# Cross-attention layer followed by a top-two mixture-of-experts feed-forward network

A Trainium2 kernel in raw Bass, and a series of changes to it. Each change is traced through the code, then its result is given.

The kernel runs three blocks, and inside each one explicit semaphores order the engines. The first pipelines 32 batches through projections, scores, exponentials, value sums and normalisation, and writes the normalised rows to `zf_d`. The second assigns each token to two experts, turns the assignments into slots of 57 tiles of 128 rows by one-hot matmuls, and runs each tile through gather, up-projection, Gelu, down-projection and scatter into `y_d`. The third loads the two result rows of every token, adds them with the factors in `wt` onto `x_all`, and stores the output part by part.

## The inputs

The reference program's inputs, by name, type and shape:

~~~text
x: float32 [32, 100, 256]
ctx_1024: float32 [32, 361, 256]
L0_xattn_Wq: float32 [256, 256]
L0_xattn_bq: float32 [256]
L0_xattn_Wk: float32 [256, 256]
L0_xattn_bk: float32 [256]
L0_xattn_Wv: float32 [256, 256]
L0_xattn_bv: float32 [256]
L0_xattn_gamma: float32 [256]
L0_xattn_beta: float32 [256]
L0_ffn_ln_g: float32 [256]
L0_ffn_ln_b: float32 [256]
L0_ffn_rW: float32 [256, 8]
L0_ffn_rb: float32 [8]
L0_ffn_W1: float32 [8, 256, 512]
L0_ffn_b1: float32 [8, 512]
L0_ffn_W2: float32 [8, 512, 256]
L0_ffn_b2: float32 [8, 256]
~~~

## The kernel

This version passes the check below. Parts that the changes do not touch are left out, as marked.

~~~python
import concourse.bass as bass
from concourse import mybir
from contextlib import ExitStack
FP32 = mybir.dt.float32
BF16 = mybir.dt.bfloat16
I32 = mybir.dt.int32
U32 = mybir.dt.uint32
ALU = mybir.AluOpType
ACT = mybir.ActivationFunctionType
AXIS = mybir.AxisListType
B, Q, D = 32, 100, 256
KEYS = 361
H, DH = 16, 16
E, HF = 8, 512
EPS = 1e-5
KT = 3
KPAD = KT * 128
LAST = KEYS - 2 * 128
PROD = [0, 0, 0, 1, 1, 2]
QPART = [0, 1, 2, 0, 1, 0]
ROWS = 16 * len(PROD)
MROWS = ROWS + 3
G = 4
NG = G * KT
TINY = 1e-30
MAGIC = 0x5F3759DF
NT = (2 * B * Q + E * 127) // 128
CH = 16
# ... lines 29 to 43 left out
    def later(self, n):
        return Tile(self.base, self.c + n)
def after(eng, sem, value):
    if isinstance(value, int) and value <= 0:
        return
    eng.wait_ge(sem, value)
# ... lines 50 to 57 left out
def build(nc, x, ctx_t, wq_t, bq, wk_t, bk, wv_t, bv, gamma, beta, ln_g, ln_b, rw, rb, w1, b1, w2, b2,
          ident_d, route_c, sum_c, kscr, qscr, zscr, zf_d, y_d, out):
    es = ExitStack()
    with es:
        def sem(name):
            return es.enter_context(nc.semaphore(name))
        def sb(stack, name, shape, dt=FP32):
            return stack.enter_context(nc.sbuf_tensor(name, shape, dt))
        def pb(stack, name, shape, dt=FP32):
            return stack.enter_context(nc.psum_tensor(name, shape, dt))
# ... lines 68 to 77 left out
        N_CONST = 13
# ... lines 79 to 86 left out
        with att:
# ... lines 88 to 153 left out
            POOL_STEPS = 3
            zft_done, zft_copied, logits_done, logits_ready = sem("zft_done"), sem("zft_copied"), sem("logits_done"), sem("logits_ready")
            M_STEPS = 4
            Z_STEPS = 3
            blk = att.enter_context(nc.Block())
            @blk.sync
            def _(sp):
                sp.dma_start(ident[:], ident_d).then_inc(const_loaded, 16)
                sp.dma_start(wq_s[:], wq_t).then_inc(const_loaded, 16)
                sp.dma_start(wk_s[:], wk_t).then_inc(const_loaded, 16)
                sp.dma_start(wv_s[:], wv_t).then_inc(const_loaded, 16)
                sp.dma_start(bq_s[:], bq).then_inc(const_loaded, 16)
                sp.dma_start(bk_s[:], bk).then_inc(const_loaded, 16)
                sp.dma_start(bv_s[:], bv.unsqueeze(0).broadcast_to([128, D])).then_inc(const_loaded, 16)
                for dst, src in zip(row_c, (gamma, beta, ln_g, ln_b)):
                    sp.dma_start(dst[:], src.unsqueeze(0).broadcast_to([Q, D])).then_inc(const_loaded, 16)
                sp.dma_start(rw_s[:], rw.rearrange("(c p) e -> p c e", p=128)).then_inc(const_loaded, 16)
                sp.dma_start(rb_s[:], rb.unsqueeze(0).broadcast_to([Q, E])).then_inc(const_loaded, 16)
                xv = x.rearrange("b q d -> q b d")
                for k in range(4):
                    sp.dma_start(x_all[:, 8 * k:8 * k + 8, :], xv[:, 8 * k:8 * k + 8, :]).then_inc(x_loaded[k], 16)
                def iteration(turn, i):
                    a, m, d, f = (Batch(turn, i + k) for k in (2, 1, -1, -3))
                    if f.valid():
                        sp.wait_ge(zf_ready, f.index + 1)
                        sp.dma_start(zf_d[f.index], zf_s[:, f.slot]).then_inc(zf_stored[f.slot], 16)
                    if a.valid():
                        after(sp, s_t_done, NG * (a.index - 2))
                        sp.dma_start(ct[:, a.slot, :, 0:KEYS], ctx_t[a.index]).then_inc(ctx_loaded[a.slot], 16)
                    if d.valid():
                        sp.wait_ge(z_step, Z_STEPS * d.index + Z_STEPS)
                        sp.dma_start(zscr[d.slot].rearrange("h q w -> q h w"), zn[:]).then_inc(z_stored[d.slot], 16)
                    if a.valid():
                        sp.wait_ge(q_low_ready, a.index + 1)
                        for s in range(3):
                            sp.dma_start(qscr[a.slot, s], q_part[:, s]).then_inc(q_stored[a.slot], 16)
                        sp.wait_ge(k_low_ready, a.index + 1)
                        for s in range(3):
                            sp.dma_start(kscr[a.slot, s], k_part[:, s]).then_inc(k_stored[a.slot], 16)
                    if d.valid():
                        sp.wait_ge(z_stored[d.slot], 16 * d.turn + 16)
                        rows = zscr[d.slot].rearrange("h q w -> (h q w)").rearrange("(r n) -> r n", n=D)
                        sp.dma_start(z_in[:, d.slot], rows).then_inc(z_loaded[d.slot], 16)
                    if a.valid():
                        sp.wait_ge(q_stored[a.slot], 48 * a.turn + 48)
                        for g, s in enumerate(QPART):
                            src = qscr[a.slot, s].rearrange("(h d) t k -> d t h k", d=DH)
                            dst = q_stack[16 * g:16 * g + 16, a.slot].rearrange("d (t h) k -> d t h k", t=2)
                            sp.dma_start(dst, src).then_inc(q_stacked[a.slot], 16)
                        sp.wait_ge(k_stored[a.slot], 48 * a.turn + 48)
                        for g, s in enumerate(PROD):
                            src = kscr[a.slot, s].rearrange("(h d) t k -> d t h k", d=DH)
                            dst = k_stack[16 * g:16 * g + 16, a.slot, :, 0:KEYS].rearrange("d (t h) k -> d t h k", t=2)
                            sp.dma_start(dst, src).then_inc(k_stacked[a.slot], 16)
                    if m.valid():
                        sp.wait_ge(m_step, M_STEPS * m.index + M_STEPS)
                        for s in range(3):
                            sp.dma_start(q_stack[ROWS + s:ROWS + s + 1, m.slot], m_part[:, s]).then_inc(m_stacked[m.slot], 16)
                sp.wait_ge(memsets, 5)
                pipeline(sp, iteration)
                for k in range(3):
                    sp.wait_ge(zf_stored[k], 16 * len(range(k, B, 3)))
            @blk.gpsimd
            def _(pool):
                for n, (dst, fill) in enumerate(((ct[:, :, :, KEYS:KPAD], 0.0), (k_stack[:, :, :, KEYS:KPAD], 0.0),
                                                 (k_stack[ROWS:128, :, :, 0:KEYS], 1.0), (v_aug[:, :, :, DH:32], 0.0),
                                                 (v_aug[:, :, :, DH:DH + 1], 1.0))):
                    nc.gpsimd.memset(dst, fill).then_inc(memsets, 1)
                    pool.wait_ge(memsets, n + 1)
                nc.gpsimd.memset(half[:], -0.5).then_inc(memsets, 1)
                pool.wait_ge(memsets, 6)
                for e in range(E):
                    pool.dma_start(w1_s[:, :, e, :], w1[e].rearrange("(c p) f -> p c f", p=128)).then_inc(w1_loaded, 16)
                g = nc.gpsimd
                def iteration(turn, i):
                    e = Batch(turn, i - 2)
                    if not e.valid():
                        return
                    n = POOL_STEPS * e.index
                    for k in range(3):
                        pool.wait_ge(norm_ready, 3 * e.index + k + 1)
                        g.tensor_tensor(rstd[:], var[:], half[:], ALU.pow).then_inc(rstd_ready, 1)
                        if k == 0:
                            pool.wait_ge(norm_ready_y, e.index + 1)
                            g.tensor_tensor(y[:], y[:], row_c[0][:], ALU.mult).then_inc(pool_step, 1)
                            pool.wait_ge(pool_step, n + 1)
                            g.tensor_tensor(y[:], y[:], row_c[1][:], ALU.add).then_inc(pool_step, 1)
                        elif k == 2:
                            pool.wait_ge(norm_ready_t, e.index + 1)
                            g.tensor_tensor(t1[:], t1[:], row_c[2][:], ALU.mult).then_inc(pool_step, 1)
                            pool.wait_ge(pool_step, n + 3)
                            after(pool, zft_done, e.index - 2)
                            after(pool, zf_stored[e.slot], 16 * e.turn)
                            g.tensor_tensor(zf_s[:, e.slot], t1[:], row_c[3][:], ALU.add).then_inc(zf_ready, 1)
                pipeline(pool, iteration, first=2)
            @blk.tensor
            def _(pe):
                def project(b, item):
                    if item == 0:
                        pe.wait_ge(d_ready, b.index + 1)
                        after(pe, v_biased, 2 * b.index - 1)
                        for c in range(2):
                            last = nc.tensor.transpose(pj[0][:, c * Q:c * Q + Q], drow[:, c * 128:c * 128 + 128], ident[0:Q, 0:Q])
                        last.then_inc(dt_done, 1)
                    elif item == 1:
                        pe.wait_ge(dt_copied, b.index + 1)
                        after(pe, v_biased, 2 * b.index)
                        for t in range(2):
                            for c in range(2):
                                last = nc.tensor.matmul(pj[1][:, t * Q:t * Q + Q], wq_s[:, c, t * 128:t * 128 + 128],
                                                        dt_s[:, c, :], start=(c == 0), stop=(c == 1))
                        last.then_inc(q_done, 1)
                    elif item < 4:
                        t = item - 2
# ... lines 268 to 271 left out
                        for c in range(2):
                            last = nc.tensor.matmul(pj[t][:, 0:KEYS], wk_s[:, c, t * 128:t * 128 + 128],
                                                    ct[:, b.slot, c, 0:KEYS], start=(c == 0), stop=(c == 1))
                        last.then_inc(k_done, 1)
                    else:
                        n = item - 4
                        pe.wait_ge(k_rest_ready, 2 * b.index + 1 + n)
                        for kt in ((0, 1), (2,))[n]:
                            for c in range(2):
                                last = nc.tensor.matmul(pj[n][:, kt % 2 * D:kt % 2 * D + D], ct[:, b.slot, c, kt * 128:kt * 128 + 128],
                                                        wv_s[:, c, :], start=(c == 0), stop=(c == 1))
                        last.then_inc(v_done, 1)
                def score_rows(b, h):
                    if h == 0:
# ... lines 286 to 290 left out
                def max_transposed(b):
                    pe.wait_ge(max_done, H * b.index + H)
                    after(pe, z_step, Z_STEPS * (b.index - 1))
                    after(pe, logits_ready, b.index - 3)
                    nc.tensor.transpose(tr[0:H, 0:Q], negmax[:], ident[0:Q, 0:Q]).then_inc(mt_done, 1)
                def scores(b, g):
                    if g == 0:
                        pe.wait_ge(m_stacked[b.slot], 48 * b.turn + 48)
                    after(pe, exp_done, NG * b.index + g - 1)
                    for j in range(4):
                        h, kt = 4 * (g // KT) + j, g % KT
                        last = nc.tensor.matmul(s_t[g % 2][:, j * Q:j * Q + Q], k_stack[0:MROWS, b.slot, h, kt * 128:kt * 128 + 128],
                                                q_stack[0:MROWS, b.slot, h, :], start=True, stop=True)
                    last.then_inc(s_t_done, 1)
                def values(b, g):
                    if g == 0:
# ... lines 307 to 311 left out
                    for j in range(4):
                        last = nc.tensor.matmul(zt[32 * j:32 * j + 32, grp * Q:grp * Q + Q], v_aug[0:n, b.slot, kt * H + 4 * grp + j, :],
                                                p_t[0:n, g % 4, j * Q:j * Q + Q], start=(kt == 0), stop=(kt == KT - 1))
                    last.then_inc(pv_done, 1)
                def z_rows(b):
                    pe.wait_ge(zt_copied, b.index + 1)
# ... lines 318 to 320 left out
                    for grp in range(G):
                        last = nc.tensor.transpose(tr[0:Q, grp * 128:grp * 128 + 128], zt_s[:, grp * Q:grp * Q + Q], ident[:])
                    last.then_inc(zrow_done, 1)
                def zf_transposed(f, d):
                    pe.wait_ge(zf_ready, f.index + 1)
                    after(pe, z_step, Z_STEPS * (d.index + 1) if d.valid() else Z_STEPS * B)
                    after(pe, logits_ready, f.index)
                    for c in range(2):
                        last = nc.tensor.transpose(tr[:, c * Q:c * Q + Q], zf_s[:, f.slot, c * 128:c * 128 + 128], ident[0:Q, 0:Q])
                    last.then_inc(zft_done, 1)
                def router(f):
                    pe.wait_ge(zft_copied, f.index + 1)
                    for c in range(2):
                        last = nc.tensor.matmul(tr[0:Q, 256:256 + E], zft[:, c * Q:c * Q + Q], rw_s[:, c, :], start=(c == 0), stop=(c == 1))
                    last.then_inc(logits_done, 1)
                pe.wait_ge(const_loaded, 16 * N_CONST)
                pe.wait_ge(memsets, 5)
# ... lines 338 to 358 left out
            @blk.scalar
            def _(act):
                def copy_parts(a, item):
                    if item == 0:
                        act.wait_ge(dt_done, a.index + 1)
                        after(act, q_done, a.index)
                        nc.scalar.activation(dt_s[:, :, :].rearrange("p c k -> p (c k)"), pj[0][:, 0:2 * Q], ACT.Copy).then_inc(dt_copied, 1)
                    elif item == 1:
                        act.wait_ge(q_done, a.index + 1)
                        before = Batch(a.turn if not a.known else 0, 0)
                        for t in range(2):
                            nc.scalar.activation(q_part[:, 0, t, :], pj[1][:, t * Q:t * Q + Q], ACT.Identity,
                                                 bias=bq_s[:, t:t + 1]).then_inc(qh_ready, 1)
                    elif item < 4:
                        t = item - 2
                        act.wait_ge(k_done, 2 * a.index + 1 + t)
                        nc.scalar.activation(k_part[:, 0, t, :], pj[t][:, 0:KEYS], ACT.Identity,
                                             bias=bk_s[:, t:t + 1]).then_inc(kh_ready, 1)
                    elif item == 4:
                        act.wait_ge(q_rest_ready, 2 * a.index + 2)
                        nc.scalar.activation(q_part[:, 1], q_rest[:], ACT.Copy).then_inc(qm_ready, 1)
                    elif item == 5:
                        act.wait_ge(k_rest_ready, 2 * a.index + 2)
                        nc.scalar.activation(k_part[:, 1], k_rest[:], ACT.Copy).then_inc(km_ready, 1)
                def exponentials(b, g):
                    act.wait_ge(s_t_done, NG * b.index + g + 1)
                    after(act, pv_done, NG * b.index + g - 3)
                    nc.scalar.activation(p_t[:, g % 4, :], s_t[g % 2][:, 0:4 * Q], ACT.Exp).then_inc(exp_done, 1)
                act.wait_ge(const_loaded, 16 * N_CONST)
                def iteration(turn, i):
                    a, p, c, d, f = (Batch(turn, i + k) for k in (2, 1, 0, -1, -3))
                    if d.valid():
                        act.wait_ge(pv_done, NG * d.index + NG)
                        after(act, zrow_done, d.index)
                        nc.scalar.activation(zt_s[:], zt[:, 0:G * Q], ACT.Copy).then_inc(zt_copied, 1)
                    for s in range(NG):
                        if c.valid():
                            exponentials(c, s)
                        if f.valid() and s == 5:
                            act.wait_ge(zft_done, f.index + 1)
                            nc.scalar.activation(zft[:], tr[:, 0:2 * Q], ACT.Copy).then_inc(zft_copied, 1)
                        if a.valid() and s < 6:
                            if s == 1 and p.valid():
                                act.wait_ge(q_stored[p.slot], 48 * p.turn + 48)
                                act.wait_ge(k_stored[p.slot], 48 * p.turn + 48)
                            copy_parts(a, s)
                pipeline(act, iteration)
            @blk.vector
            def _(dve):
# ... lines 408 to 413 left out
                with dve.Fori(0, B) as b:
                    v.bn_stats(stats0[:, b, :], x_all[:, b, :]).then_inc(stats0_done, 1)
                dve.wait_ge(stats0_done, B)
                count = [0]
# ... lines 418 to 439 left out
                def projections(a, item):
                    if item == 0:
                        after(dve, dt_done, a.index)
                        v.tensor_scalar(drow[:], x_all[:, a.index, :], mean0[:, bass.ds(a.index, 1)], rstd0[:, bass.ds(a.index, 1)],
                                        ALU.subtract, ALU.mult).then_inc(d_ready, 1)
                    elif item == 1:
                        for t in range(2):
# ... lines 447 to 470 left out
                    elif item == 6:
                        dve.wait_ge(v_biased, 2 * a.index + 2)
                        v.tensor_scalar(v_neg[:], v_raw[:], 0.0, None, ALU.min).then_inc(v_neg_ready, 1)
                    elif item == 7:
                        dve.wait_ge(v_neg_ready, a.index + 1)
# ... lines 476 to 496 left out
                def guard(b, g):
                    dve.wait_ge(exp_done, NG * b.index + g + 1)
                    v.tensor_scalar(p_t[:, g % 4, :], p_t[:, g % 4, :], 0.0, None, ALU.max).then_inc(p_ready, 1)
                def z_normalised(b):
                    heads = tr[0:Q, :].rearrange("q (h w) -> q h w", w=32)
                    n = Z_STEPS * b.index
                    dve.wait_ge(zrow_done, b.index + 1)
                    v.tensor_scalar(den[:], heads[:, :, DH], TINY, None, ALU.max).then_inc(z_step, 1)
                    dve.wait_ge(z_step, n + 1)
                    v.reciprocal(rden[:], den[:]).then_inc(z_step, 1)
# ... lines 507 to 510 left out
                    v.tensor_tensor(zn[:], heads[:, :, 0:DH], rden[:].unsqueeze(2).broadcast_to([Q, H, DH]),
                                    ALU.mult).then_inc(z_step, 1)
                def tail(b, part):
                    n = TAIL * b.index + TAIL_AT[part]
                    k = [n]
                    def step(ins):
                        k[0] += 1
                        ins.then_inc(tail_step, 1)
                        dve.wait_ge(tail_step, k[0])
                    def statistics(src):
                        step(v.bn_stats(st6[:], src))
                        v.tensor_copy(var[:], st6[:, 1:2])
                        step(v.bn_aggr(mv[:], st6[:]))
                        v.tensor_scalar(var[:], mv[:, 1:2], EPS, None, ALU.add).then_inc(norm_ready, 1)
                    xb = x_all[:, b.index, :]
                    if part == 0:
# ... lines 527 to 532 left out
                    elif part == 1:
                        dve.wait_ge(rstd_ready, 3 * b.index + 1)
                        v.tensor_scalar(y[:], u[:], mv[:, 0:1], rstd[:], ALU.subtract, ALU.mult).then_inc(norm_ready_y, 1)
                    elif part == 2:
                        dve.wait_ge(pool_step, POOL_STEPS * b.index + 2)
                        step(v.tensor_tensor(y[:], y[:], xb, ALU.add))
                        statistics(y[:])
                    elif part == 3:
                        dve.wait_ge(rstd_ready, 3 * b.index + 2)
                        step(v.tensor_scalar(u[:], y[:], mv[:, 0:1], rstd[:], ALU.subtract, ALU.mult))
                        v.tensor_tensor(xb, y[:], u[:], ALU.add).then_inc(x2_step, 1)
                        statistics(u[:])
                    elif part == 4:
                        dve.wait_ge(rstd_ready, 3 * b.index + 3)
                        v.tensor_scalar(t1[:], u[:], mv[:, 0:1], rstd[:], ALU.subtract, ALU.mult).then_inc(norm_ready_t, 1)
                    assert part == 4 or k[0] == TAIL * b.index + TAIL_AT[part + 1] if b.known else True
                TAIL_AT = (0, 4, 4, 7, 10)
                TAIL = 10
# ... lines 551 to 575 left out
        with ffn:
            w2_s = sb(ffn, "w2_s", [128, 4, E, D])
            b1_s = sb(ffn, "b1_s", [128, E, HF])
            b2_s = sb(ffn, "b2_s", [128, E, D])
            cst = sb(ffn, "cst", [Q, E + B + 128 + B])
            sums = sb(ffn, "sums", [Q, 2 * Q])
            rev, steps, lanes, token = cst[:, 0:E], cst[:, E:E + B], cst[:, E + B:E + B + 128], cst[:, E + B + 128:]
            pr = sb(ffn, "pr", [Q, B, E])
            big = [sb(ffn, f"big{k}", [Q, B, E]) for k in range(2)]
            choice = sb(ffn, "choice", [Q, 2, B, E])
            cum = [sb(ffn, f"cum{k}", [Q, 16 + B, E]) for k in range(2)]
            col = [sb(ffn, f"col{k}", [Q, B]) for k in range(4)]
            pos = sb(ffn, "pos", [Q, 2, B])
            pos_i = [sb(ffn, f"pos_i{k}", [Q, 2, B], I32) for k in range(3)]
            lane = sb(ffn, "lane", [Q, 2, B])
            tile_of = sb(ffn, "tile_of", [Q, 2, B])
            code = sb(ffn, "code", [Q, 2, B])
            over = sb(ffn, "over", [Q, E, B])
            ends = [sb(ffn, f"ends{k}", [Q, 4 + E]) for k in range(2)]
            first = sb(ffn, "first", [Q, E])
            past = sb(ffn, "past", [Q, NT, E])
            te = sb(ffn, "te", [Q, NT])
            te_i = sb(ffn, "te_i", [Q, NT], I32)
            lane_hot = sb(ffn, "lane_hot", [Q, 2, CH, 128])
            picked = sb(ffn, "picked", [Q, 2, CH, NT])
            slot_c = sb(ffn, "slot_c", [128, NT])
            idx_t = [sb(ffn, f"idx_t{k}", [128, NT]) for k in range(2)]
            idx_g = sb(ffn, "idx_g", [128, 2], U32)
            idx_s = sb(ffn, "idx_s", [128, 2], U32)
            zg = sb(ffn, "zg", [128, 2, D])
            zgt = sb(ffn, "zgt", [128, 2, 2 * 128])
            hid = sb(ffn, "hid", [128, 2, HF])
            hidt = sb(ffn, "hidt", [128, 2, HF])
            ys = sb(ffn, "ys", [128, 2, D])
            p_zt = pb(ffn, "p_zt", [128, 512])
            p_h = [pb(ffn, f"p_h{k}", [128, 512]) for k in range(2)]
            p_ht = [pb(ffn, f"p_ht{k}", [128, 512]) for k in range(2)]
            p_y = [pb(ffn, f"p_y{k}", [128, 512]) for k in range(2)]
            p_r = pb(ffn, "p_r", [128, 512])
            w2_loaded, cst_loaded, x2_stored = sem("w2_loaded"), sem("cst_loaded"), sem("x2_stored")
# ... lines 616 to 624 left out
            def _(sp):
                sp.dma_start(cst[:], route_c).then_inc(cst_loaded, 16)
                sp.dma_start(sums[:], sum_c).then_inc(cst_loaded, 16)
                for e in range(E):
                    sp.dma_start(w2_s[:, :, e, :], w2[e].rearrange("(c p) f -> p c f", p=128)).then_inc(w2_loaded, 16)
                sp.dma_start(b1_s[:], b1.unsqueeze(0).broadcast_to([128, E, HF])).then_inc(w2_loaded, 16)
                sp.dma_start(b2_s[:], b2.unsqueeze(0).broadcast_to([128, E, D])).then_inc(w2_loaded, 16)
            N_W2 = 16 * (E + 2)
            def tiles(eng, step):
                for k in range(2):
                    step(Tile(0, k))
                with eng.Fori(1, (NT - 5) // 2) as turn:
                    for r in range(2):
                        step(Tile(turn, r))
                for k in range(NT - 5, NT):
                    step(Tile(0, k))
            @blk.tensor
            def _(pe):
                pe.wait_ge(cst_loaded, 32)
                pe.wait_ge(picks_ready, 1)
                big0 = big[0][:].rearrange("q b e -> q (b e)")
                nc.tensor.matmul(p_r[0:Q, 0:B * E], sums[:, 0:Q], big0, start=True, stop=True)
                nc.tensor.matmul(p_r[0:Q, B * E:2 * B * E], sums[:, Q:2 * Q], big0, start=True, stop=True).then_inc(sums_done, 1)
                for n in range(2 * B):
                    if n % 4 == 0:
                        pe.wait_ge(hot_ready, 2 * n + 8)
                    last = nc.tensor.matmul(p_y[0][:, 0:NT], lane_hot[:, n // CH % 2, n % CH, :], picked[:, n // CH % 2, n % CH],
                                            start=(n == 0), stop=(n == 2 * B - 1))
                    if n % CH == CH - 1:
                        last.then_inc(picked_done, 1)
                def rows_transposed(k):
                    pe.wait_ge(gathered[k.slot], 16 * k.turn + 16)
                    after(pe, zgt_copied, k.index)
                    for c in range(2):
                        last = nc.tensor.transpose(p_zt[:, c * 128:c * 128 + 128], zg[:, k.slot, c * 128:c * 128 + 128], ident[:])
                    last.then_inc(zgt_done, 1)
                def up(k):
                    e = pe.value_load(te_i[0:1, bass.ds(k.index, 1)], min_val=0, max_val=E - 1)
                    pe.wait_ge(zgt_copied, k.index + 1)
                    after(pe, biased, k.index - 1)
                    for c in range(2):
                        last = nc.tensor.matmul(p_h[k.slot][:], zgt[:, k.slot, c * 128:c * 128 + 128], w1_s[:, c, bass.ds(e, 1), :].rearrange("p e f -> p (e f)"),
                                                start=(c == 0), stop=(c == 1))
                    last.then_inc(up_done, 1)
                def hidden_transposed(k):
                    pe.wait_ge(gelu_done, k.index + 1)
                    after(pe, ht_copied, k.index - 1)
                    for c in range(4):
                        last = nc.tensor.transpose(p_ht[k.slot][:, c * 128:c * 128 + 128], hid[:, k.slot, c * 128:c * 128 + 128], ident[:])
                    last.then_inc(ht_done, 1)
                def down(k):
                    e = pe.value_load(te_i[0:1, bass.ds(k.index, 1)], min_val=0, max_val=E - 1)
                    pe.wait_ge(ht_copied, k.index + 1)
                    after(pe, y_ready, k.index - 1)
                    for c in range(4):
                        last = nc.tensor.matmul(p_y[k.slot][:, 0:D], hidt[:, k.slot, c * 128:c * 128 + 128], w2_s[:, c, bass.ds(e, 1), :].rearrange("p e f -> p (e f)"),
                                                start=(c == 0), stop=(c == 3))
                    last.then_inc(down_done, 1)
                def step(k):
                    if not k.known or k.index + 2 < NT:
                        rows_transposed(k.later(2))
                    if not k.known or k.index + 1 < NT:
                        up(k.later(1))
                    hidden_transposed(k)
                    if not k.known or k.index >= 1:
                        down(k.later(-1))
                pe.wait_ge(tiles_known, 1)
                pe.wait_ge(w2_loaded, N_W2)
                pe.wait_ge(w1_loaded, 16 * E)
                rows_transposed(Tile(0, 0))
                rows_transposed(Tile(0, 1))
                up(Tile(0, 0))
                tiles(pe, step)
                down(Tile(0, NT - 1))
            @blk.scalar
            def _(act):
                act.wait_ge(route_step, 2)
                nc.scalar.activation(pr[:].rearrange("q b e -> q (b e)"), big[1][:].rearrange("q b e -> q (b e)"), ACT.Exp).then_inc(exp_ready, 1)
                def up(k):
                    act.wait_ge(zgt_done, k.index + 1)
                    after(act, up_done, k.index - 1)
                    nc.scalar.activation(zgt[:, k.slot], p_zt[:, 0:256], ACT.Copy).then_inc(zgt_copied, 1)
                def gelu(k):
                    act.wait_ge(biased, k.index + 1)
                    nc.scalar.activation(hid[:, k.slot], hid[:, k.slot], ACT.Gelu).then_inc(gelu_done, 1)
                def step(k):
                    if not k.known or k.index + 2 < NT:
                        up(k.later(2))
                    act.wait_ge(ht_done, k.index + 1)
                    after(act, down_done, k.index - 1)
                    nc.scalar.activation(hidt[:, k.slot], p_ht[k.slot][:], ACT.Copy).then_inc(ht_copied, 1)
                    if not k.known or k.index + 1 < NT:
                        gelu(k.later(1))
                up(Tile(0, 0))
                up(Tile(0, 1))
                gelu(Tile(0, 0))
                tiles(act, step)
            @blk.gpsimd
            def _(pool):
                gathers = [pool.alloc_register(f"gathers{k}") for k in range(2)]
                scatters = [pool.alloc_register(f"scatters{k}") for k in range(2)]
                pool.reg_mov(gathers[0], 1)
                pool.reg_mov(scatters[0], 1)
                zf_rows = zf_d.rearrange("b q d -> (b q) d")
                def gather(k):
                    pool.wait_ge(idx_g_ready, k.index + 1 if k.known else gathers[k.slot])
                    pool.reg_add(gathers[1 - k.slot], gathers[k.slot], 1)
                    pool.indirect_dma_start(zg[:, k.slot, :], None, zf_rows, bass.IndirectOffsetOnAxis(idx_g[:, k.slot:k.slot + 1], 0),
                                            bounds_check=B * Q - 1).then_inc(gathered[k.slot], 16)
                gather(Tile(0, 0))
                gather(Tile(0, 1))
                gather(Tile(0, 2))
                gather(Tile(0, 3))
                def step(k):
                    if not k.known or k.index + 4 < NT:
                        gather(k.later(4))
                    if k.known and k.index == 0:
                        return
                    k = k.later(-1)
                    pool.wait_ge(y_ready, k.index + 1 if k.known else scatters[k.slot])
                    pool.reg_add(scatters[1 - k.slot], scatters[k.slot], 1)
                    pool.indirect_dma_start(y_d, bass.IndirectOffsetOnAxis(idx_s[:, k.slot:k.slot + 1], 0), ys[:, k.slot, :], None,
                                            bounds_check=2 * B * Q - 1, oob_is_err=False).then_inc(scattered[k.slot], 16)
                tiles(pool, step)
                step(Tile(0, NT))
                for s in range(2):
                    pool.wait_ge(scattered[s], 16 * len(range(s, NT, 2)))
            @blk.vector
            def _(dve):
                v = nc.vector
                n = [0]
                def step(ins):
                    n[0] += 1
                    ins.then_inc(route_step, 1)
                    dve.wait_ge(route_step, n[0])
# ... lines 760 to 778 left out
                step(v.tensor_tensor(big[0][:], choice[:, 0], choice[:, 1], ALU.add))
                v.tensor_copy(col[3][:], wt[:, 0]).then_inc(picks_ready, 1)
                step(v.tensor_tensor(col[0][:], wt[:, 0], wt[:, 1], ALU.add))
                step(v.tensor_scalar(col[0][:], col[0][:], 1e-8, None, ALU.max))
# ... lines 783 to 802 left out
                step(v.tensor_tensor(past[:], lanes[:, 0:NT].unsqueeze(2).broadcast_to([Q, NT, E]),
                                     ends[en][:, 4:].unsqueeze(1).broadcast_to([Q, NT, E]), ALU.is_ge))
                step(v.tensor_reduce(te[:], past[:], AXIS.X, ALU.add))
                step(v.tensor_scalar(te_i[:], te[:], float(E - 1), None, ALU.min))
                step(v.tensor_tensor(big[1][:], cum[at][:, 15:15 + B, :], first[:].unsqueeze(1).broadcast_to([Q, B, E]), ALU.add))
                step(v.tensor_tensor(big[1][:].rearrange("q b e -> q (b e)"), p_r[0:Q, 0:B * E], big[1][:].rearrange("q b e -> q (b e)"), ALU.add))
                for c in range(2):
                    step(v.tensor_tensor(pr[:], big[1][:], choice[:, c], ALU.mult))
                    step(v.tensor_reduce(pos[:, c], pr[:], AXIS.X, ALU.add))
                    step(v.tensor_scalar(code[:, c], token, float(c * B * Q), None, ALU.add))
                step(v.tensor_copy(pos_i[0][:], pos[:]))
                step(v.tensor_scalar(pos_i[1][:], pos_i[0][:], 7, None, ALU.logical_shift_right))
                step(v.tensor_scalar(pos_i[2][:], pos_i[0][:], 127, None, ALU.bitwise_and))
                step(v.tensor_copy(tile_of[:], pos_i[1][:]))
                step(v.tensor_copy(lane[:], pos_i[2][:]))
                for m in range(2 * B // CH):
                    c, b0, h = m * CH // B, m * CH % B, m % 2
                    if m >= 2:
                        dve.wait_ge(picked_done, m - 1)
                    for j in range(CH):
                        def part(t):
                            return t[:, c, b0 + j:b0 + j + 1]
                        v.tensor_scalar(picked[:, h, j], lanes[:, 0:NT], part(tile_of), part(code), ALU.is_equal, ALU.mult).then_inc(hot_ready, 1)
                        v.tensor_scalar(lane_hot[:, h, j], lanes, part(lane), None, ALU.is_equal).then_inc(hot_ready, 1)
                dve.wait_ge(picked_done, 2 * B // CH)
                step(v.tensor_copy(slot_c[:], p_y[0][:, 0:NT]))
                cd = slot_c[:]
                step(v.tensor_scalar(idx_t[0][:], cd, float(B * Q), -float(B * Q), ALU.is_gt, ALU.mult))
                step(v.tensor_tensor(idx_t[0][:], idx_t[0][:], cd, ALU.add))
                step(v.tensor_scalar(idx_t[0][:], idx_t[0][:], -1.0, 0.0, ALU.add, ALU.max))
                step(v.tensor_scalar(idx_t[1][:], cd, 0.0, float(4 * B * Q), ALU.is_equal, ALU.mult))
                step(v.tensor_tensor(idx_t[1][:], idx_t[1][:], cd, ALU.add))
                step(v.tensor_scalar(idx_t[1][:], idx_t[1][:], -1.0, None, ALU.add))
                v.tensor_copy(past[:, 0, :], past[:, 1, :]).then_inc(tiles_known, 1)
                def to_gather(k):
                    v.tensor_scalar(idx_g[:, k.slot:k.slot + 1], idx_t[0][:, bass.ds(k.index, 1)], 0.0, None, ALU.add).then_inc(idx_g_ready, 1)
                def bias(k):
                    e = dve.value_load(te_i[0:1, bass.ds(k.index, 1)], min_val=0, max_val=E - 1)
                    dve.wait_ge(up_done, k.index + 1)
                    after(dve, ht_done, k.index - 1)
                    v.tensor_tensor(hid[:, k.slot], p_h[k.slot][:], b1_s[:, bass.ds(e, 1), :].rearrange("p e f -> p (e f)"), ALU.add).then_inc(biased, 1)
                def result(k):
                    e = dve.value_load(te_i[0:1, bass.ds(k.index, 1)], min_val=0, max_val=E - 1)
                    after(dve, scattered[k.slot], 16 * k.turn)
                    v.tensor_scalar(idx_s[:, k.slot:k.slot + 1], idx_t[1][:, bass.ds(k.index, 1)], 0.0, None, ALU.add).then_inc(idx_s_ready, 1)
                    dve.wait_ge(down_done, k.index + 1)
                    dve.wait_ge(idx_s_ready, k.index + 1)
                    v.tensor_tensor(ys[:, k.slot], p_y[k.slot][:, 0:D], b2_s[:, bass.ds(e, 1), :].rearrange("p e f -> p (e f)"), ALU.add).then_inc(y_ready, 1)
                def tile_step(k):
                    if not k.known or k.index + 1 < NT:
                        bias(k.later(1))
                    if not k.known or k.index >= 1:
                        result(k.later(-1))
                    if not k.known or k.index + 4 < NT:
                        dve.wait_ge(zgt_done, k.index + 3)
                        to_gather(k.later(4))
                dve.wait_ge(w2_loaded, N_W2)
                to_gather(Tile(0, 0))
                to_gather(Tile(0, 1))
                for k in (2, 3):
                    dve.wait_ge(zgt_done, k - 1)
                    to_gather(Tile(0, k))
                bias(Tile(0, 0))
                tiles(dve, tile_step)
                result(Tile(0, NT - 1))
        end = ExitStack()
        with end:
            PARTS = 4
            W = B // PARTS
            y1 = [[sb(end, f"y{c}_{k}", [Q, W, D]) for k in range(2)] for c in range(2)]
            y_loaded = [sem(f"y_loaded{k}") for k in range(PARTS)]
            sum_step = sem("sum_step")
            blk = end.enter_context(nc.Block())
            yv = y_d.rearrange("(c b q) d -> c q b d", c=2, q=Q)
            ov = out.rearrange("b q d -> q b d")
            @blk.sync
            def _(sp):
                for m in range(PARTS):
                    if m >= 2:
                        sp.wait_ge(sum_step, 2 * W * (m - 1))
                    for c in range(2):
                        sp.dma_start(y1[c][m % 2][:], yv[c, :, m * W:m * W + W]).then_inc(y_loaded[m], 16)
            @blk.scalar
            def _(act):
                for m in range(PARTS):
                    act.wait_ge(sum_step, 2 * W * (m + 1))
                    act.dma_start(ov[:, m * W:m * W + W], x_all[:, m * W:m * W + W]).then_inc(out_stored, 16)
                act.wait_ge(out_stored, 16 * PARTS)
            @blk.vector
            def _(dve):
                for m in range(PARTS):
                    dve.wait_ge(y_loaded[m], 32)
                    for c in range(2):
                        for j in range(W):
                            xb = x_all[:, m * W + j, :]
                            nc.vector.scalar_tensor_tensor(xb, y1[c][m % 2][:, j, :], wt[:, c, m * W + j:m * W + j + 1], xb, ALU.mult, ALU.add).then_inc(sum_step, 1)
                        dve.wait_ge(sum_step, W * (2 * m + c + 1))
TAIL_SLOTS = (0, 2, 5, 7, 9)
def kernel(**inputs):
    import numpy as np
    import concourse.bacc as bacc
    from concourse.bass_utils import run_bass_kernel_spmd
    def lay(w):
        return np.ascontiguousarray(np.asarray(w).T.reshape(2, 128, D).transpose(1, 0, 2))
    p = {k.replace("L0_", ""): np.asarray(v) for k, v in inputs.items()}
    ctx = p["ctx_1024"]
    arrays = {
        "x": p["x"],
        "ctx_t": np.ascontiguousarray(ctx.transpose(0, 2, 1).reshape(B, 2, 128, KEYS).transpose(0, 2, 1, 3)),
        "wq_t": lay(p["xattn_Wq"]), "bq": p["xattn_bq"].reshape(2, 128).T,
        "wk_t": lay(p["xattn_Wk"]), "bk": p["xattn_bk"].reshape(2, 128).T,
        "wv_t": lay(p["xattn_Wv"]), "bv": p["xattn_bv"],
        "gamma": p["xattn_gamma"], "beta": p["xattn_beta"],
        "ln_g": p["ffn_ln_g"], "ln_b": p["ffn_ln_b"], "rw": p["ffn_rW"], "rb": p["ffn_rb"],
        "w1": p["ffn_W1"], "b1": p["ffn_b1"], "w2": p["ffn_W2"], "b2": p["ffn_b2"],
        "ident_d": np.eye(128, dtype=np.float32),
        "route_c": np.concatenate([np.tile(np.concatenate([np.arange(E, 0, -1), 128 * np.arange(B), np.arange(128)]), (Q, 1)),
                                   1 + np.arange(B) * Q + np.arange(Q)[:, None]], 1).astype(np.float32),
        "sum_c": np.concatenate([np.triu(np.ones((Q, Q)), 1), np.ones((Q, Q))], 1).astype(np.float32),
    }
    nc = bacc.Bacc("TRN2", target_bir_lowering=False, num_devices=1)
    args = {k: nc.dram_tensor("in_" + k, a.shape, mybir.dt.from_np(a.dtype), kind="ExternalInput").ap() for k, a in arrays.items()}
    args["kscr"] = nc.dram_tensor("kscr", [3, 3, 128, 2, KEYS], BF16, kind="Internal").ap()
    args["qscr"] = nc.dram_tensor("qscr", [3, 3, 128, 2, Q], BF16, kind="Internal").ap()
    args["zscr"] = nc.dram_tensor("zscr", [3, H, Q, DH], FP32, kind="Internal").ap()
    args["zf_d"] = nc.dram_tensor("zf_d", [B, Q, D], FP32, kind="Internal").ap()
    args["y_d"] = nc.dram_tensor("y_d", [2 * B * Q, D], FP32, kind="Internal").ap()
    args["out"] = nc.dram_tensor("out_x", [B, Q, D], FP32, kind="ExternalOutput").ap()
    build(nc, **args)
    r = run_bass_kernel_spmd(nc, [{"in_" + k: np.ascontiguousarray(a) for k, a in arrays.items()}], core_ids=[0])
    return r.results[0]["out_x"]
~~~

## The check

Each version is built for the chip and then run in the instruction-level simulator with its race detector on. The run must end, and the outputs must be finite and agree with the reference within bounds. A version can fail by a data race (a PSUM bank conflict among them), a semaphore race, a deadlock, NaN or inf, wrong values, a read of memory that it has not written, or a refusal by the build. The simulator fills memory that was never written with NaN and refuses most reads of bytes that still belong to an earlier tile.

## Change 1, to the kernel above

~~~diff
--- before.py
+++ after.py
@@ -590,14 +590,16 @@
             lane = sb(ffn, "lane", [Q, 2, B])
             tile_of = sb(ffn, "tile_of", [Q, 2, B])
             code = sb(ffn, "code", [Q, 2, B])
+            code_p = [sb(ffn, f"code_p{k}", [Q, 2, B]) for k in range(2)]
             over = sb(ffn, "over", [Q, E, B])
             ends = [sb(ffn, f"ends{k}", [Q, 4 + E]) for k in range(2)]
             first = sb(ffn, "first", [Q, E])
             past = sb(ffn, "past", [Q, NT, E])
             te = sb(ffn, "te", [Q, NT])
             te_i = sb(ffn, "te_i", [Q, NT], I32)
-            lane_hot = sb(ffn, "lane_hot", [Q, 2, CH, 128])
-            picked = sb(ffn, "picked", [Q, 2, CH, NT])
+            lane_hot = sb(ffn, "lane_hot", [Q, 2, CH, 128], BF16)
+            picked = sb(ffn, "picked", [Q, 2, CH, 2, NT], BF16)
+            lanes_b = sb(ffn, "lanes_b", [Q, 128], BF16)
             slot_c = sb(ffn, "slot_c", [128, NT])
             idx_t = [sb(ffn, f"idx_t{k}", [128, NT]) for k in range(2)]
             idx_g = sb(ffn, "idx_g", [128, 2], U32)
@@ -647,8 +649,9 @@
                 nc.tensor.matmul(p_r[0:Q, B * E:2 * B * E], sums[:, Q:2 * Q], big0, start=True, stop=True).then_inc(sums_done, 1)
                 for n in range(2 * B):
                     if n % 4 == 0:
-                        pe.wait_ge(hot_ready, 2 * n + 8)
-                    last = nc.tensor.matmul(p_y[0][:, 0:NT], lane_hot[:, n // CH % 2, n % CH, :], picked[:, n // CH % 2, n % CH],
+                        pe.wait_ge(hot_ready, 3 * n + 12)
+                    last = nc.tensor.matmul(p_y[0][:, 0:2 * NT], lane_hot[:, n // CH % 2, n % CH, :],
+                                            picked[:, n // CH % 2, n % CH].rearrange("q a t -> q (a t)"),
                                             start=(n == 0), stop=(n == 2 * B - 1))
                     if n % CH == CH - 1:
                         last.then_inc(picked_done, 1)
@@ -658,8 +661,9 @@
                     for c in range(2):
                         last = nc.tensor.transpose(p_zt[:, c * 128:c * 128 + 128], zg[:, k.slot, c * 128:c * 128 + 128], ident[:])
                     last.then_inc(zgt_done, 1)
-                def up(k):
-                    e = pe.value_load(te_i[0:1, bass.ds(k.index, 1)], min_val=0, max_val=E - 1)
+                def expert(k):
+                    return pe.value_load(te_i[0:1, bass.ds(k.index, 1)], min_val=0, max_val=E - 1)
+                def up(k, e):
                     pe.wait_ge(zgt_copied, k.index + 1)
                     after(pe, biased, k.index - 1)
                     for c in range(2):
@@ -681,10 +685,12 @@
                                                 start=(c == 0), stop=(c == 3))
                     last.then_inc(down_done, 1)
                 def step(k):
+                    more = not k.known or k.index + 1 < NT
+                    e = expert(k.later(1)) if more else None
                     if not k.known or k.index + 2 < NT:
                         rows_transposed(k.later(2))
-                    if not k.known or k.index + 1 < NT:
-                        up(k.later(1))
+                    if more:
+                        up(k.later(1), e)
                     hidden_transposed(k)
                     if not k.known or k.index >= 1:
                         down(k.later(-1))
@@ -693,7 +699,7 @@
                 pe.wait_ge(w1_loaded, 16 * E)
                 rows_transposed(Tile(0, 0))
                 rows_transposed(Tile(0, 1))
-                up(Tile(0, 0))
+                up(Tile(0, 0), expert(Tile(0, 0)))
                 tiles(pe, step)
                 down(Tile(0, NT - 1))
             @blk.scalar
@@ -815,6 +821,12 @@
                 step(v.tensor_scalar(pos_i[2][:], pos_i[0][:], 127, None, ALU.bitwise_and))
                 step(v.tensor_copy(tile_of[:], pos_i[1][:]))
                 step(v.tensor_copy(lane[:], pos_i[2][:]))
+                step(v.tensor_copy(pos_i[0][:], code[:]))
+                step(v.tensor_scalar(pos_i[1][:], pos_i[0][:], 7, None, ALU.logical_shift_right))
+                step(v.tensor_scalar(pos_i[2][:], pos_i[0][:], 127, None, ALU.bitwise_and))
+                step(v.tensor_copy(code_p[0][:], pos_i[1][:]))
+                step(v.tensor_copy(code_p[1][:], pos_i[2][:]))
+                step(v.tensor_copy(lanes_b[:], lanes))
                 for m in range(2 * B // CH):
                     c, b0, h = m * CH // B, m * CH % B, m % 2
                     if m >= 2:
@@ -822,10 +834,12 @@
                     for j in range(CH):
                         def part(t):
                             return t[:, c, b0 + j:b0 + j + 1]
-                        v.tensor_scalar(picked[:, h, j], lanes[:, 0:NT], part(tile_of), part(code), ALU.is_equal, ALU.mult).then_inc(hot_ready, 1)
-                        v.tensor_scalar(lane_hot[:, h, j], lanes, part(lane), None, ALU.is_equal).then_inc(hot_ready, 1)
+                        for a in range(2):
+                            v.tensor_scalar(picked[:, h, j, a], lanes_b[:, 0:NT], part(tile_of), part(code_p[a]), ALU.is_equal, ALU.mult).then_inc(hot_ready, 1)
+                        v.tensor_scalar(lane_hot[:, h, j], lanes_b[:], part(lane), None, ALU.is_equal).then_inc(hot_ready, 1)
                 dve.wait_ge(picked_done, 2 * B // CH)
-                step(v.tensor_copy(slot_c[:], p_y[0][:, 0:NT]))
+                step(v.tensor_copy(idx_t[0][:], p_y[0][:, 0:NT]))
+                step(v.scalar_tensor_tensor(slot_c[:], idx_t[0][:], 128.0, p_y[0][:, NT:2 * NT], ALU.mult, ALU.add))
                 cd = slot_c[:]
                 step(v.tensor_scalar(idx_t[0][:], cd, float(B * Q), -float(B * Q), ALU.is_gt, ALU.mult))
                 step(v.tensor_tensor(idx_t[0][:], idx_t[0][:], cd, ALU.add))
@@ -867,9 +881,9 @@
                 result(Tile(0, NT - 1))
         end = ExitStack()
         with end:
-            PARTS = 4
+            PARTS = 8
             W = B // PARTS
-            y1 = [[sb(end, f"y{c}_{k}", [Q, W, D]) for k in range(2)] for c in range(2)]
+            y1 = [[sb(end, f"y{c}_{k}", [Q, W, D]) for k in range(PARTS)] for c in range(2)]
             y_loaded = [sem(f"y_loaded{k}") for k in range(PARTS)]
             sum_step = sem("sum_step")
             blk = end.enter_context(nc.Block())
~~~

The one-hot routing matmuls move to BF16 with `code` split into two parts, `up` takes its expert loaded earlier, and `PARTS` and the `y1` lists grow to eight. Two things are to be checked: whether every value in `picked`, `lane_hot` and `lanes_b` is exact in BF16 so that `slot_c` rebuilds `code`, and whether the `hot_ready` threshold covers all writes its four matmuls read.

`lanes` is `np.arange(128)`, so `lanes_b` holds 0 to 127, and `lane_hot` holds 0 or 1. `token` runs from 1 to 3200 and `code` adds `c * B * Q`, which gives 1 to 6400. The shift by 7 makes `code_p[0]` 0 to 50, and the mask makes `code_p[1]` 0 to 127. BF16 represents every integer up to 256, so all operands are exact. The sums accumulate in fp32, and 128 times the first half plus the second rebuilds `code`. That instruction reads `idx_t[0]` from SBUF and one half of `p_y[0]`, within the single PSUM tensor input that the Trainium skill's PSUM page allows.

Each step n of the matmul loop now has three increments of `hot_ready`, two for `picked` and one for `lane_hot`. The wait `3 * n + 12` equals 3(n + 4), the count after step n + 3, and at n = 60 it is 192 = 3 × 64.

In the combine, the sixteen `y1` buffers of 4 KiB take 64 KiB, no more than `w2_s`, `b1_s`, `b2_s` and the BF16 `lane_hot` (32, 16, 8 and 8 KiB) held together on `ffn`. The loads still use `m % 2` and wait for 8(m − 1), the count after part m − 2. `expert` reads `te_i` after `tiles_known`.

Verdict: it passes the check.

Result: the version passed the check.

## Change 2, on top of change 1

~~~diff
--- before.py
+++ after.py
@@ -892,10 +892,8 @@
             @blk.sync
             def _(sp):
                 for m in range(PARTS):
-                    if m >= 2:
-                        sp.wait_ge(sum_step, 2 * W * (m - 1))
                     for c in range(2):
-                        sp.dma_start(y1[c][m % 2][:], yv[c, :, m * W:m * W + W]).then_inc(y_loaded[m], 16)
+                        sp.dma_start(y1[c][m][:], yv[c, :, m * W:m * W + W]).then_inc(y_loaded[m], 16)
             @blk.scalar
             def _(act):
                 for m in range(PARTS):
@@ -909,7 +907,7 @@
                     for c in range(2):
                         for j in range(W):
                             xb = x_all[:, m * W + j, :]
-                            nc.vector.scalar_tensor_tensor(xb, y1[c][m % 2][:, j, :], wt[:, c, m * W + j:m * W + j + 1], xb, ALU.mult, ALU.add).then_inc(sum_step, 1)
+                            nc.vector.scalar_tensor_tensor(xb, y1[c][m][:, j, :], wt[:, c, m * W + j:m * W + j + 1], xb, ALU.mult, ALU.add).then_inc(sum_step, 1)
                         dve.wait_ge(sum_step, W * (2 * m + c + 1))
 TAIL_SLOTS = (0, 2, 5, 7, 9)
 def kernel(**inputs):
~~~

The final combine indexes `y1` by `m` instead of `m % 2`, and the loads on the sync queue no longer wait on `sum_step`. Two things are to be checked: whether `y1[c]` holds a separate buffer for every `m`, so that no load overwrites data still to be read, and whether the vector engine reads `y1[c][m]` only after both loads counted by `y_loaded[m]` have landed.

In the version it starts from, `PARTS` is 8 and each `y1[c]` is built with `for k in range(PARTS)`, so the indices 0 to 7 name eight distinct buffers, already allocated. The loop takes m from 0 to 7 and loads `y1[0][m]` and `y1[1][m]` once each, four batches per part. A buffer that is written once has no earlier reader, so the wait on `sum_step` has no hazard to order. The source `y_d` is only read in this block, and the loads of parts 0 and 1 already began without that wait.

Both loads of part m increment `y_loaded[m]` by 16, and no other load touches that semaphore. The Trainium skill's DMA page says that only the full count shows that all data has landed; for two loads this is 32, the value in `dve.wait_ge(y_loaded[m], 32)`. The multiply-adds that follow read `y1[c][m]` under the same m. They raise `sum_step` by 8 per part, so the store's `2 * W * (m + 1)` is still the count after part m.

Verdict: it passes the check.

Result: the version passed the check.

## Change 3, to the kernel above

~~~diff
--- before.py
+++ after.py
@@ -879,24 +879,23 @@
             def _(sp):
                 for m in range(PARTS):
                     if m >= 2:
-                        sp.wait_ge(sum_step, 2 * W * (m - 1))
+                        sp.wait_ge(sum_step, 2 * m - 2)
                     for c in range(2):
                         sp.dma_start(y1[c][m % 2][:], yv[c, :, m * W:m * W + W]).then_inc(y_loaded[m], 16)
             @blk.scalar
             def _(act):
                 for m in range(PARTS):
-                    act.wait_ge(sum_step, 2 * W * (m + 1))
+                    act.wait_ge(sum_step, 2 * m + 2)
                     act.dma_start(ov[:, m * W:m * W + W], x_all[:, m * W:m * W + W]).then_inc(out_stored, 16)
                 act.wait_ge(out_stored, 16 * PARTS)
             @blk.vector
             def _(dve):
                 for m in range(PARTS):
                     dve.wait_ge(y_loaded[m], 32)
-                    for c in range(2):
-                        for j in range(W):
-                            xb = x_all[:, m * W + j, :]
-                            nc.vector.scalar_tensor_tensor(xb, y1[c][m % 2][:, j, :], wt[:, c, m * W + j:m * W + j + 1], xb, ALU.mult, ALU.add).then_inc(sum_step, 1)
-                        dve.wait_ge(sum_step, W * (2 * m + c + 1))
+                    nc.vector.tensor_tensor(y1[0][m % 2][:], y1[0][m % 2][:], y1[1][m % 2][:], ALU.add).then_inc(sum_step, 1)
+                    dve.wait_ge(sum_step, 2 * m + 1)
+                    xm = x_all[:, m * W:m * W + W]
+                    nc.vector.tensor_tensor(xm, xm, y1[0][m % 2][:], ALU.add).then_inc(sum_step, 1)
 TAIL_SLOTS = (0, 2, 5, 7, 9)
 def kernel(**inputs):
     import numpy as np
~~~

The per-batch `scalar_tensor_tensor` loop of the final combine becomes two `tensor_tensor` adds per part, with the `sum_step` thresholds recounted. Two things are to be checked: whether the rows loaded into `y1` already carry the factors in `wt`, so that plain adds give the weighted sum, and whether each `sum_step` threshold is reached only after the adds that its load or store depends on.

A row of `y_d` starts as a gather from `zf_d`, passes `up`, `ACT.Gelu` and `down`, and receives `b2_s` in the add that writes `ys`; the scatter then places it by `idx_s`. `wt` is an operand of none of these steps. The kernel applies it in the combine, where `scalar_tensor_tensor` multiplies `y1[c][m % 2][:, j, :]` by `wt[:, c, m * W + j:m * W + j + 1]` before adding. The factor differs by query, choice and batch, and its pair is summed into `col[0]`, which is floored at 1e-8 as for a division by the sum, so it is not a constant one. The new adds form x + y0 + y1 in place of x + wt0·y0 + wt1·y1, and both expert rows enter unscaled.

Each part now raises `sum_step` twice. The load of part m waits for `2 * m - 2`, the count after both adds of part m − 2. The second add waits for `2 * m + 1`, after its own first add, and the store waits for `2 * m + 2`. This order holds, so the output is complete and free of races, but its values are wrong.

Verdict: it gives wrong values.

Result: the version gave wrong values.

~~~text
output 0 (32, 100, 256): relative error 2.116e-01 (under 2e-2 is asked for); farthest at (29, 21, 239): 8.086767196655273 for 4.514732360839844
~~~
